# A change to a kernel

A Trainium2 kernel in raw Bass. Each change is traced through the code before it is run; then its result is given, and at the end why.

## The inputs

From the reference program:

~~~python
kernel_name = 'mk_adj_resnorm_d1_adj_256_44df92'
_drawn_inputs = setup_inputs
def setup_inputs(seed: int = 0):
    np.random.seed(seed)
    _w = jnp.asarray
    def _rec_inputs():
        import jax
        import jax.numpy as jnp
        _gk = jax.random.key(seed)
        x = -0.0005146 + 1 * jax.random.normal(jax.random.fold_in(_gk, 1), (8, 2048, 256), jnp.float32)
        _w = (1.0 + jnp.arange(2048, dtype=jnp.float32)) ** -0.5
        _w = _w / _w.mean()
        _pij = jnp.clip(0.015625 * _w[:, None] * _w[None, :], 0.0, 1.0)
        _a = jax.random.uniform(jax.random.fold_in(_gk, 2), (8, 2048, 2048)) < _pij
        adj = _a.astype(jnp.int32)
        return x, adj
    x, adj = _rec_inputs()
    def _L0_gnn_setup():
        import jax, jax.numpy as jnp
        import numpy as np
        B, N, C, OUT, S = (4, 2048, 256, 256, 25)
        DENSITY = 0.008
        key = jax.random.key(seed)
        kA, kX, kW = jax.random.split(key, 3)
        A = jax.random.bernoulli(kA, DENSITY, (B, N, N)).astype(jnp.int32)
        X = jax.random.normal(kX, (B, N, C), dtype=jnp.float32)
        W = jax.random.normal(kW, (2 * C, OUT), dtype=jnp.float32) * np.float32(1.0 / np.sqrt(2 * C))
        b = jnp.zeros((OUT,), dtype=jnp.float32)
        return {'A': A, 'X': X, 'W': W, 'b': b}
    _L0_gnn_all = _L0_gnn_setup()
    _L0_gnn_in = {k: v for k, v in _L0_gnn_all.items() if k in ('W', 'b', )}
    del _L0_gnn_all
    return {
        "x": x,
        "adj": adj,
        "L0_gnn_W": _L0_gnn_in["W"],
        "L0_gnn_b": _L0_gnn_in["b"],
    }
def setup_inputs(seed=0):
    import zlib
    import numpy as np
    out = dict(_drawn_inputs(seed))
    spreads = {'L0_gnn_b': (0.0, 0.1)}
    factors = {}
    for name, (base, spread) in spreads.items():
        noise = np.random.default_rng([zlib.crc32(name.encode()), seed]).standard_normal(out[name].shape)
        drawn = base * np.exp(spread * noise) if base else spread * noise
        out[name] = jnp.asarray(drawn.astype(out[name].dtype))
    for name, factor in factors.items():
        out[name] = (out[name] * factor).astype(out[name].dtype)
    return out
~~~

## The kernel

This version passes the check below.

~~~python
from contextlib import ExitStack
import concourse.bass as bass
from concourse import mybir
P = 128
S = 25
WINDOW = (2, 3, 4, 5, 5, 6)
LOW = len(WINDOW)
FAR = S - LOW
WORD = 8
TOP = 32
WORDS_KEPT = S + 1
CAND = WORDS_KEPT * WORD
SELF = 1024.0
PARTS = 3
BANK = 512
EPS = 1e-5
BIG = 3.4028234663852886e38
ALU = mybir.AluOpType
ACT = mybir.ActivationFunctionType
AX = mybir.AxisListType
BF16 = mybir.dt.bfloat16
F16 = mybir.dt.float16
F32 = mybir.dt.float32
I32 = mybir.dt.int32
def build(nc, x, adj, w, bias, out):
    B, N, C = x.shape
    OUT = w.shape[1]
    TILES = B * N // P
    PAIRS = TILES // 2
    PER_GRAPH = N // P
    PPG = PER_GRAPH // 2
    CHUNKS = N // P
    NW = N // WORD
    WPC = P // WORD
    CT = C // P
    KT = w.shape[0] // P
    WIN = max(WINDOW)
    HOTS = sum(WINDOW)
    HOT_AT = [sum(WINDOW[:q]) for q in range(LOW)]
    OFF = N + WORD
    assert TILES % 2 == 0 and PER_GRAPH % 2 == 0 and KT == 2 * CT
    assert 1 < WIN and WIN * P < SELF and N <= 2 * SELF
    x_rows = x.rearrange("b n c -> (b n) c")
    x_tiles = x.rearrange("b (t p) c -> (b t) p c", p=P)
    x_heads = x[:, 0:WIN * P, :].rearrange("b (c p) f -> b p c f", p=P)
    adj_tiles = adj.rearrange("b (t p) m -> (b t) p m", p=P)
    out_tiles = out.rearrange("b (t p) c -> (b t) p c", p=P)
    with ExitStack() as ctx:
        def sb(name, shape, dt):
            return ctx.enter_context(nc.sbuf_tensor(name, shape, dt))
        def ps(name, shape, dt):
            return ctx.enter_context(nc.psum_tensor(name, shape, dt))
        def sem(name):
            return ctx.enter_context(nc.semaphore(name))
        ident_b = sb("ident_b", [P, P], BF16)
        ident_f = sb("ident_f", [P, P], F32)
        ones_b = sb("ones_b", [P, P], BF16)
        before_b = sb("before_b", [P, P], BF16)
        pack_f = sb("pack_f", [P, WPC], F32)
        pack_tmp = sb("pack_tmp", [P, WPC, WORD], F32)
        pack = sb("pack", [P, WPC], BF16)
        word_rank = sb("word_rank", [P, NW], F32)
        bit_of = sb("bit_of", [P, WORDS_KEPT, WORD], I32)
        behind = sb("behind", [P, WORDS_KEPT, WORD], F32)
        row_base = sb("row_base", [P, PAIRS], F32)
        edge = sb("edge", [P, LOW], F32)
        ones_row = sb("ones_row", [1, P], F32)
        ones_col = sb("ones_col", [P, 1], F32)
        w_sb = sb("w_sb", [P, KT, OUT], F32)
        b_row = sb("b_row", [1, OUT], F32)
        eps_col = sb("eps_col", [P, 1], F32)
        adj_sb = sb("adj_sb", [P, 2, N], I32)
        x_sb = sb("x_sb", [P, 2, C], F32)
        sign = sb("sign", [P, 2, N], BF16)
        mask_t = sb("mask_t", [P, 2, N], BF16)
        rank = sb("rank", [P, 2, WIN * P], F16)
        hot = sb("hot", [P, 2, HOTS * P], BF16)
        got = sb("got", [P, 2, FAR, C], F32)
        index = sb("index", [P, 2, FAR], I32)
        index_low = sb("index_low", [P, 2, LOW], I32)
        flag = sb("flag", [1, 2], I32)
        low = sb("low", [P, 2], F32)
        high = sb("high", [P, 2], F32)
        agg = sb("agg", [P, 2, C], F32)
        h_t = sb("h_t", [P, 2, KT * P], F32)
        y = sb("y", [P, 2, OUT], F32)
        stat = sb("stat", [P, 2, 2], F32)
        std = sb("std", [P, 2], F32)
        rstd = sb("rstd", [P, 2], F32)
        shift = sb("shift", [P, 2], F32)
        result = sb("result", [P, 2, OUT], F32)
        got_low = sb("got_low", [P, LOW, C], F32)
        x_rest = sb("x_rest", [P, WIN, C], F32)
        parts_next = sb("parts_next", [P, WIN, PARTS, C], BF16)
        parts = sb("parts", [P, WIN, PARTS, C], BF16)
        ranked = sb("ranked", [P, NW], F32)
        key = sb("key", [P, NW], F32)
        word_top = sb("word_top", [P, TOP], F32)
        word_int = sb("word_int", [P, WORDS_KEPT], I32)
        word_at = sb("word_at", [P, WORDS_KEPT], I32)
        bits_on = sb("bits_on", [P, WORDS_KEPT, WORD], I32)
        score = sb("score", [P, WORDS_KEPT, WORD], F32)
        cand = sb("cand", [P, CAND], F32)
        top = sb("top", [P, TOP], F32)
        first = sb("first", [P, 1], F32)
        spare = sb("spare", [P, FAR], F32)
        empty_low = sb("empty_low", [P, LOW], F32)
        fill = sb("fill", [P, FAR], F32)
        chosen = sb("chosen", [P, FAR], F32)
        outside = sb("outside", [P, LOW], F32)
        over = sb("over", [P, LOW], F32)
        far_max = sb("far_max", [P, C], F32)
        low_max = sb("low_max", [P, C], F32)
        both_max = sb("both_max", [P, C], F32)
        halves = sb("halves", [P, 6], F32)
        turned_ps = ps("turned_ps", [P, N], BF16)
        rank_ps = turned_ps[:].bitcast(F32)
        bits_ps = ps("bits_ps", [P, BANK], F32)
        low_ps = ps("low_ps", [P, LOW, C], F32)
        ht_ps = ps("ht_ps", [P, KT * P], F32)
        layer_ps = ht_ps[:, 0:OUT]
        flag_ps = ht_ps[0:1, OUT:OUT + LOW]
        const_pool = sem("const_pool")
        const_vec = sem("const_vec")
        weights_in = sem("weights_in")
        adj_in = [sem(f"adj_in{i}") for i in range(2)]
        x_in = [sem(f"x_in{i}") for i in range(2)]
        sign_ready = sem("sign_ready")
        turned = sem("turned")
        mask_ready = sem("mask_ready")
        ranks_in_ps = sem("ranks_in_ps")
        rank_ready = sem("rank_ready")
        bits_ready = sem("bits_ready")
        bits_used = sem("bits_used")
        hot_ready = sem("hot_ready")
        index_ready = sem("index_ready")
        over_ready = sem("over_ready")
        flag_in_ps = sem("flag_in_ps")
        flag_ready = sem("flag_ready")
        far_begun = sem("far_begun")
        low_begun = sem("low_begun")
        flag_known = sem("flag_known")
        flag_seen = sem("flag_seen")
        gathered = [sem(f"gathered{i}") for i in range(2)]
        low_gathered = sem("low_gathered")
        low_settled = sem("low_settled")
        got_used = sem("got_used")
        low_ready = sem("low_ready")
        agg_ready = sem("agg_ready")
        ht_ready = sem("ht_ready")
        ht_moved = sem("ht_moved")
        layer_ready = sem("layer_ready")
        y_ready = sem("y_ready")
        stat_ready = sem("stat_ready")
        std_ready = sem("std_ready")
        scale_ready = sem("scale_ready")
        result_ready = sem("result_ready")
        stored = [sem(f"stored{i}") for i in range(2)]
        split_in = sem("split_in")
        part_ready = sem("part_ready")
        rest_ready = sem("rest_ready")
        parts_placed = sem("parts_placed")
        vec = sem("vec")
        CONST_FILLS = 11 + WORD + LOW
        CONST_POOL = CONST_FILLS + 4 + WORD
        block = ctx.enter_context(nc.Block())
        @block.sync
        def _(sp):
            def load_adj(t, i):
                sp.dma_start(adj_sb[:, i, :], adj_tiles[t]).then_inc(adj_in[i], 16)
            def load_x(t, i):
                sp.dma_start(x_sb[:, i, :], x_tiles[t]).then_inc(x_in[i], 16)
            def load_split(g):
                sp.dma_start(x_rest[:], x_heads[g]).then_inc(split_in, 16)
            def store(t, i):
                sp.dma_start(out_tiles[t], result[:, i, :]).then_inc(stored[i], 16)
            def step(j, i, first=False, last=False):
                if not last:
                    sp.wait_ge(sign_ready, 2 * j + i + 1)
                    load_adj(2 * j + (i + 2), i)
                if not first:
                    if not (last and i == 1):
                        sp.wait_ge(y_ready, 2 * j + i)
                        load_x(2 * j + (i + 1), 1 - i)
                    sp.wait_ge(result_ready, 2 * j + i)
                    store(2 * j + (i - 1), 1 - i)
            load_adj(0, 0)
            load_adj(1, 1)
            load_split(0)
            load_x(0, 0)
            load_x(1, 1)
            sp.dma_start(w_sb[:], w.rearrange("(k p) o -> p k o", p=P)).then_inc(weights_in, 16)
            sp.dma_start(b_row[:], bias.rearrange("(a o) -> a o", a=1)).then_inc(weights_in, 16)
            step(0, 0, first=True)
            sp.wait_ge(sign_ready, 2)
            load_adj(3, 1)
            sp.wait_ge(y_ready, 1)
            load_x(2, 0)
            sp.wait_ge(result_ready, 1)
            store(0, 0)
            with sp.Fori(1, PAIRS - 1) as j:
                with sp.If(j % PPG == PPG - 1):
                    sp.wait_ge(part_ready, PARTS * ((j + 1) // PPG))
                    load_split((j + 1) // PPG)
                step(j, 0)
                step(j, 1)
            step(PAIRS - 1, 0, last=True)
            step(PAIRS - 1, 1, last=True)
            sp.wait_ge(result_ready, TILES)
            store(TILES - 1, 1)
            for i in range(2):
                sp.wait_ge(stored[i], 16 * PAIRS)
        @block.gpsimd
        def _(pool):
            pool.memset(ident_b[:], 0.0).then_inc(const_pool, 1)
            pool.memset(ident_f[:], 0.0).then_inc(const_pool, 1)
            pool.memset(pack_tmp[:], 0.0).then_inc(const_pool, 1)
            pool.memset(ones_row[:], 1.0).then_inc(const_pool, 1)
            pool.memset(ones_col[:], 1.0).then_inc(const_pool, 1)
            pool.memset(ones_b[:], 1.0).then_inc(const_pool, 1)
            pool.memset(before_b[:], 1.0).then_inc(const_pool, 1)
            pool.memset(eps_col[:], EPS).then_inc(const_pool, 1)
            pool.iota(word_rank[:], pattern=[[-256, NW]], base=256 * NW, channel_multiplier=0,
                      allow_small_or_imprecise_dtypes=True).then_inc(const_pool, 1)
            pool.iota(behind[:], pattern=[[0, WORDS_KEPT], [-1, WORD]], base=WORD, channel_multiplier=0,
                      allow_small_or_imprecise_dtypes=True).then_inc(const_pool, 1)
            pool.iota(row_base[:].rearrange("p (b h) -> p b h", b=B), pattern=[[N, B], [0, PPG]],
                      base=OFF, channel_multiplier=0,
                      allow_small_or_imprecise_dtypes=True).then_inc(const_pool, 1)
            for c in range(WORD):
                pool.memset(bit_of[:, :, c], 1 << (WORD - 1 - c)).then_inc(const_pool, 1)
            for q in range(LOW):
                pool.memset(edge[:, q:q + 1], float(OFF - WINDOW[q] * P)).then_inc(const_pool, 1)
            pool.wait_ge(const_pool, CONST_FILLS)
            for m in (ident_b, ident_f):
                pool.affine_select(out=m[:], in_=m[:], compare_op=ALU.not_equal, fill=1.0, base=0,
                                   pattern=[[-1, P]], channel_multiplier=1).then_inc(const_pool, 1)
            pool.affine_select(out=before_b[:], in_=before_b[:], compare_op=ALU.is_gt, fill=0.0, base=0,
                               pattern=[[1, P]], channel_multiplier=-1).then_inc(const_pool, 1)
            for c in range(WORD):
                pool.affine_select(out=pack_tmp[:, :, c], in_=pack_tmp[:, :, c], compare_op=ALU.not_equal,
                                   fill=float(1 << (WORD - 1 - c)), base=-c, pattern=[[-WORD, WPC]],
                                   channel_multiplier=1).then_inc(const_pool, 1)
            pool.wait_ge(const_pool, CONST_POOL - 1)
            pool.affine_select(out=before_b[:], in_=before_b[:], compare_op=ALU.not_equal, fill=SELF, base=0,
                               pattern=[[-1, P]], channel_multiplier=1).then_inc(const_pool, 1)
            def gather(out, at, done):
                pool.indirect_dma_start(
                    out=out, out_offset=None, in_=x_rows,
                    in_offset=bass.IndirectOffsetOnAxis(ap=at, axis=0)).then_inc(done, 16)
            def step(j, i, used_before=True, reduced_before=True):
                pool.wait_ge(index_ready, 2 * j + i + 1)
                if used_before:
                    pool.wait_ge(got_used, 2 * j + i - 1)
                pool.sem_inc(far_begun, 1)
                for s in range(FAR):
                    gather(got[:, i, s, :], index[:, i, s:s + 1], gathered[i])
                pool.wait_ge(flag_ready, 2 * j + i + 1)
                pool.sem_inc(flag_known, 1)
                overflow = pool.value_load(flag[0:1, i:i + 1])
                with pool.If(overflow != 0):
                    if reduced_before:
                        pool.wait_ge(agg_ready, 2 * j + i)
                    pool.sem_inc(low_begun, 1)
                    for q in range(LOW):
                        gather(got_low[:, q, :], index_low[:, i, q:q + 1], low_gathered)
                    pool.drain()
                pool.sem_inc(low_settled, 1)
            step(0, 0, used_before=False, reduced_before=False)
            step(0, 1, used_before=False)
            with pool.Fori(1, PAIRS) as j:
                step(j, 0)
                step(j, 1)
        @block.scalar
        def _(act):
            def make_mask(j, i):
                act.wait_ge(adj_in[i], 16 * (j + 1))
                act.activation(sign[:, i, :], adj_sb[:, i, :], ACT.Sign).then_inc(sign_ready, 1)
            def move_mask(j, i):
                act.wait_ge(turned, 2 * j + i + 1)
                act.activation(mask_t[:, i, :], turned_ps[:], ACT.Square).then_inc(mask_ready, 1)
                act.wait_ge(ranks_in_ps, 2 * j + i + 1)
                act.activation(rank[:, i, :], rank_ps[:, 0:WIN * P], ACT.Copy).then_inc(rank_ready, 1)
            def move_h(j, i):
                act.wait_ge(ht_ready, 2 * j + i + 1)
                act.activation(h_t[:, i, :], ht_ps[:], ACT.Copy).then_inc(ht_moved, 1)
            def finish(j, i, stored_before=True):
                act.wait_ge(stat_ready, 2 * j + i + 1)
                act.activation(std[:, i:i + 1], stat[:, i, 1:2], ACT.Sqrt, bias=eps_col[:]).then_inc(std_ready, 1)
                if stored_before:
                    act.wait_ge(stored[i], 16 * j)
                act.wait_ge(scale_ready, 2 * j + i + 1)
                act.activation(result[:, i, :], y[:, i, :], ACT.Identity, bias=shift[:, i:i + 1],
                               scale=rstd[:, i:i + 1]).then_inc(result_ready, 1)
            def make_part(g, n):
                if n == 0:
                    act.wait_ge(split_in, 16 * (g + 1))
                else:
                    act.wait_ge(rest_ready, (PARTS - 1) * g + n)
                act.activation(parts_next[:, :, n, :], x_rest[:], ACT.Copy).then_inc(part_ready, 1)
            def place_parts(g, t=None):
                act.wait_ge(part_ready, PARTS * (g + 1))
                if t is not None:
                    act.wait_ge(low_ready, t)
                act.activation(parts[:], parts_next[:], ACT.Copy).then_inc(parts_placed, 1)
            act.wait_ge(const_pool, CONST_FILLS)
            for i in range(2):
                make_mask(0, i)
                move_mask(0, i)
            for n in range(PARTS):
                make_part(0, n)
            place_parts(0)
            def step(j, i, first=False, last=False, stored_before=True):
                if not last:
                    make_mask(j + 1, i)
                if not first:
                    finish(j - 1 + i, 1 - i, stored_before)
                if not last:
                    move_mask(j + 1, i)
                move_h(j, i)
            step(0, 0, first=True)
            step(0, 1, stored_before=False)
            step(1, 0, stored_before=False)
            step(1, 1)
            with act.Fori(2, PAIRS - 1) as j:
                with act.If(j % PPG == 0):
                    place_parts(j // PPG, 2 * j)
                with act.If(j % PPG == PPG - 1):
                    make_part((j + 1) // PPG, 0)
                step(j, 0)
                with act.If(j % PPG == PPG - 1):
                    make_part((j + 1) // PPG, 1)
                step(j, 1)
                with act.If(j % PPG == PPG - 1):
                    make_part((j + 1) // PPG, 2)
            step(PAIRS - 1, 0, last=True)
            step(PAIRS - 1, 1, last=True)
            finish(PAIRS - 1, 1)
        @block.tensor
        def _(pe):
            def prepare(j, i, first=False):
                pe.wait_ge(sign_ready, 2 * j + i + 1)
                if not first:
                    pe.wait_ge(rank_ready, 2 * j + i)
                for c in range(CHUNKS):
                    mm = pe.transpose(turned_ps[:, c * P:(c + 1) * P], sign[:, i, c * P:(c + 1) * P], ident_b[:])
                mm.then_inc(turned, 1)
                pe.wait_ge(mask_ready, 2 * j + i + 1)
                for a in range(0, WIN, BANK // P):
                    b = min(a + BANK // P, WIN)
                    pe.matmul(rank_ps[:, a * P:b * P], before_b[:], mask_t[:, i, a * P:b * P],
                              start=True, stop=False, skip_group_check=True)
                    for c in range(b - 1):
                        to = max(a, c + 1)
                        mm = pe.matmul(rank_ps[:, to * P:b * P].rearrange("p (c r) -> p c r", r=P), ones_b[:],
                                       mask_t[:, i, None, c * P:(c + 1) * P].to_broadcast([P, b - to, P]),
                                       start=False, stop=(c == b - 2), skip_group_check=True)
                mm.then_inc(ranks_in_ps, 1)
                if not first:
                    pe.wait_ge(bits_used, 2 * j + i)
                for c in range(CHUNKS):
                    mm = pe.matmul(bits_ps[:, c * WPC:(c + 1) * WPC], mask_t[:, i, c * P:(c + 1) * P],
                                   pack[:], start=True, stop=True)
                mm.then_inc(bits_ready, 1)
            def fetch_low(j, i, g, first=False):
                pe.wait_ge(hot_ready, 2 * j + i + 1)
                pe.wait_ge(parts_placed, g + 1)
                if not first:
                    pe.wait_ge(agg_ready, 2 * j + i)
                for q in range(LOW):
                    for c in range(WINDOW[q]):
                        at = (HOT_AT[q] + c) * P
                        for n in range(PARTS):
                            mm = pe.matmul(low_ps[:, q, :], hot[:, i, at:at + P], parts[:, c, n, :],
                                           start=(c == 0 and n == 0), stop=(c == WINDOW[q] - 1 and n == PARTS - 1),
                                           skip_group_check=True)
                mm.then_inc(low_ready, 1)
            def sum_over(j, i, bank_used=True):
                pe.wait_ge(over_ready, 2 * j + i + 1)
                if bank_used:
                    pe.wait_ge(y_ready, 2 * j + i - 1)
                pe.matmul(flag_ps, ones_col[:], over[:], start=True, stop=True,
                          skip_group_check=True).then_inc(flag_in_ps, 1)
            def layer(j, i, first=False):
                pe.wait_ge(x_in[i], 16 * (j + 1))
                if not first:
                    pe.wait_ge(y_ready, 2 * j + i)
                pe.wait_ge(agg_ready, 2 * j + i + 1)
                for c in range(CT):
                    pe.transpose(ht_ps[:, c * P:(c + 1) * P], x_sb[:, i, c * P:(c + 1) * P], ident_f[:])
                for c in range(CT):
                    mm = pe.transpose(ht_ps[:, (CT + c) * P:(CT + c + 1) * P], agg[:, i, c * P:(c + 1) * P],
                                      ident_f[:])
                mm.then_inc(ht_ready, 1)
                pe.wait_ge(ht_moved, 2 * j + i + 1)
                pe.matmul(layer_ps, ones_row[:], b_row[:], start=True, stop=False)
                for k in range(KT):
                    mm = pe.matmul(layer_ps, h_t[:, i, k * P:(k + 1) * P], w_sb[:, k, :],
                                   start=False, stop=(k == KT - 1))
                mm.then_inc(layer_ready, 1)
            pe.wait_ge(const_pool, CONST_POOL)
            pe.wait_ge(const_vec, 2)
            prepare(0, 0, first=True)
            prepare(0, 1)
            sum_over(0, 0, bank_used=False)
            fetch_low(0, 0, 0, first=True)
            prepare(1, 0)
            sum_over(0, 1, bank_used=False)
            pe.wait_ge(weights_in, 32)
            layer(0, 0, first=True)
            fetch_low(0, 1, 0)
            prepare(1, 1)
            sum_over(1, 0)
            layer(0, 1)
            with pe.Fori(1, PAIRS - 1) as j:
                fetch_low(j, 0, j // PPG)
                prepare(j + 1, 0)
                sum_over(j, 1)
                layer(j, 0)
                fetch_low(j, 1, j // PPG)
                prepare(j + 1, 1)
                sum_over(j + 1, 0)
                layer(j, 1)
            fetch_low(PAIRS - 1, 0, B - 1)
            sum_over(PAIRS - 1, 1)
            layer(PAIRS - 1, 0)
            fetch_low(PAIRS - 1, 1, B - 1)
            layer(PAIRS - 1, 1)
        @block.vector
        def _(dve):
            links = [0]
            def link(ins):
                ins.then_inc(vec, 1)
                links[0] += 1
                dve.wait_ge(vec, links[0])
            def restart():
                dve.sem_clear(vec)
                links[0] = 0
            def top_of(values, best):
                for r in range(0, TOP, 8):
                    link(dve.max(best[:, r:r + 8], values))
                    if r + 8 < TOP:
                        link(dve.match_replace(values, best[:, r:r + 8], values, 0.0))
            def find(j, i):
                dve.wait_ge(bits_ready, 2 * j + i + 1)
                link(dve.scalar_tensor_tensor(ranked[:], bits_ps[:, 0:NW], 0.0, word_rank[:], ALU.is_gt, ALU.mult))
                link(dve.tensor_tensor(key[:], ranked[:], bits_ps[:, 0:NW], ALU.add))
                dve.engine_nop().then_inc(bits_used, 1)
                top_of(key[:], word_top)
                link(dve.tensor_copy(word_int[:], word_top[:, 0:WORDS_KEPT]))
                link(dve.tensor_scalar(word_at[:], word_int[:], 8, 3, ALU.logical_shift_right,
                                       ALU.logical_shift_left))
                dve.tensor_tensor(bits_on[:], word_int[:, :, None].to_broadcast([P, WORDS_KEPT, WORD]),
                                  bit_of[:], ALU.bitwise_and)
                link(dve.tensor_tensor(score[:], word_at[:, :, None].to_broadcast([P, WORDS_KEPT, WORD]),
                                       behind[:], ALU.add))
                link(dve.scalar_tensor_tensor(cand[:], bits_on[:].rearrange("p a b -> p (a b)"), 0.0,
                                              score[:].rearrange("p a b -> p (a b)"), ALU.is_gt, ALU.mult))
                top_of(cand[:], top)
                link(dve.tensor_tensor(outside[:], top[:, 0:LOW], edge[:], ALU.is_le))
                dve.tensor_tensor(over[:], outside[:], top[:, S - 1:S - 1 - LOW:-1],
                                  ALU.mult).then_inc(over_ready, 1)
                dve.tensor_scalar(low[:, i:i + 1], top[:, S:S + 1], 0.0, -BIG, ALU.is_gt, ALU.mult)
                dve.tensor_scalar(high[:, i:i + 1], top[:, 0:1], 0.0, BIG, ALU.is_gt, ALU.mult)
                link(dve.tensor_scalar_max(first[:], top[:, 0:1], float(WORD + 1)))
                link(dve.tensor_scalar(empty_low[:], top[:, 0:LOW], 0.0, first[:], ALU.is_equal, ALU.mult))
                dve.tensor_copy(spare[:, 0:FAR - LOW], first[:].to_broadcast([P, FAR - LOW]))
                link(dve.tensor_tensor(spare[:, FAR - 1:FAR - 1 - LOW:-1], empty_low[:], top[:, 0:LOW], ALU.add))
                base = row_base[:, bass.ds(j, 1)]
                dve.tensor_scalar(index_low[:, i, :], spare[:, FAR - LOW:FAR], -1.0, base, ALU.mult, ALU.add)
                link(dve.scalar_tensor_tensor(fill[:], top[:, LOW:S], 0.0, spare[:], ALU.is_equal, ALU.mult))
                link(dve.tensor_tensor(chosen[:], fill[:], top[:, LOW:S], ALU.add))
                dve.tensor_scalar(index[:, i, :], chosen[:], -1.0, base, ALU.mult, ALU.add).then_inc(index_ready, 1)
                dve.wait_ge(rank_ready, 2 * j + i + 1)
                for q in range(LOW):
                    ins = dve.tensor_scalar(hot[:, i, HOT_AT[q] * P:(HOT_AT[q] + WINDOW[q]) * P],
                                            rank[:, i, 0:WINDOW[q] * P], SELF + q, None, ALU.is_equal)
                ins.then_inc(hot_ready, 1)
            def take_flag(j, i):
                dve.wait_ge(flag_in_ps, 2 * j + i + 1)
                dve.tensor_reduce(flag[:, i:i + 1], flag_ps, AX.X, ALU.max).then_inc(flag_ready, 1)
            def reduce(j, i, follow=None):
                dve.wait_ge(flag_ready, 2 * j + i + 1)
                dve.sem_inc(flag_seen, 1)
                overflow = dve.value_load(flag[0:1, i:i + 1])
                dve.wait_ge(gathered[i], 16 * FAR * (j + 1))
                dve.tensor_reduce(far_max[:], got[:, i, :, :].rearrange("p k c -> p c k"), AX.X,
                                  ALU.max).then_inc(got_used, 1)
                if follow:
                    take_flag(*follow)
                with dve.If(overflow != 0):
                    dve.wait_ge(low_settled, 2 * j + i + 1)
                    dve.wait_ge(low_ready, 2 * j + i + 1)
                    dve.tensor_reduce(low_max[:], got_low[:].rearrange("p q c -> p c q"), AX.X, ALU.max)
                with dve.If(overflow == 0):
                    dve.wait_ge(low_ready, 2 * j + i + 1)
                    dve.tensor_reduce(low_max[:], low_ps[:].rearrange("p q c -> p c q"), AX.X, ALU.max)
                link(dve.engine_nop())
                link(dve.tensor_tensor(both_max[:], far_max[:], low_max[:], ALU.max))
                dve.tensor_scalar(agg[:, i, :], both_max[:], low[:, i:i + 1], high[:, i:i + 1],
                                  ALU.max, ALU.min).then_inc(agg_ready, 1)
            def finish(j, i):
                dve.wait_ge(layer_ready, 2 * j + i + 1)
                dve.scalar_tensor_tensor(y[:, i, :], layer_ps, 0.0, x_sb[:, i, :], ALU.max,
                                         ALU.add).then_inc(y_ready, 1)
                dve.wait_ge(y_ready, 2 * j + i + 1)
                link(dve.bn_stats(halves[:], y[:, i, :]))
                dve.bn_aggr(stat[:, i, :], halves[:]).then_inc(stat_ready, 1)
                dve.wait_ge(std_ready, 2 * j + i + 1)
                link(dve.reciprocal(rstd[:, i:i + 1], std[:, i:i + 1]))
                dve.scalar_tensor_tensor(shift[:, i:i + 1], stat[:, i, 0:1], -1.0, rstd[:, i:i + 1],
                                         ALU.mult, ALU.mult).then_inc(scale_ready, 1)
            def take_off(g, n):
                dve.wait_ge(part_ready, PARTS * g + n + 1)
                dve.tensor_tensor(x_rest[:], x_rest[:], parts_next[:, :, n, :], ALU.subtract).then_inc(rest_ready, 1)
            dve.wait_ge(const_pool, CONST_POOL)
            dve.tensor_reduce(pack_f[:], pack_tmp[:], AX.X, ALU.add).then_inc(const_vec, 1)
            dve.wait_ge(const_vec, 1)
            dve.tensor_copy(pack[:], pack_f[:]).then_inc(const_vec, 1)
            find(0, 0)
            take_off(0, 0)
            take_off(0, 1)
            take_flag(0, 0)
            find(0, 1)
            reduce(0, 0, (0, 1))
            find(1, 0)
            finish(0, 0)
            reduce(0, 1, (1, 0))
            restart()
            with dve.Fori(1, PAIRS - 1) as j:
                find(j, 1)
                finish(j - 1, 1)
                with dve.If(j % PPG == PPG - 1):
                    take_off((j + 1) // PPG, 0)
                reduce(j, 0, (j, 1))
                find(j + 1, 0)
                finish(j, 0)
                with dve.If(j % PPG == PPG - 1):
                    take_off((j + 1) // PPG, 1)
                reduce(j, 1, (j + 1, 0))
                restart()
            find(PAIRS - 1, 1)
            finish(PAIRS - 2, 1)
            reduce(PAIRS - 1, 0, (PAIRS - 1, 1))
            finish(PAIRS - 1, 0)
            reduce(PAIRS - 1, 1)
            finish(PAIRS - 1, 1)
_INS = ["x", "adj", "L0_gnn_W", "L0_gnn_b"]
def kernel(**inputs):
    import numpy as np
    import concourse.bacc as bacc
    from concourse.bass_utils import run_bass_kernel_spmd
    nc = bacc.Bacc("TRN2", target_bir_lowering=False, num_devices=1)
    arrays, args = {}, []
    for name in _INS:
        a = np.ascontiguousarray(inputs[name])
        arrays[f"in_{name}"] = a
        args.append(nc.dram_tensor(f"in_{name}", a.shape, mybir.dt.from_np(a.dtype), kind="ExternalInput").ap())
    out = nc.dram_tensor("out", inputs["x"].shape, F32, kind="ExternalOutput").ap()
    build(nc, *args, out)
    return run_bass_kernel_spmd(nc, [arrays], core_ids=[0]).results[0]["out"]
~~~

## The check

Each version is built for the chip and then run in the instruction-level simulator with its race detector on. The run must end, and the outputs must be finite and agree with the reference within bounds. A version can fail by a data race, a semaphore race, a deadlock, NaN or inf, wrong values, a read of memory that it has not written, or a refusal by the build. The simulator fills memory that was never written with NaN and refuses most reads of bytes that still belong to an earlier tile.

## Change 1, to the kernel above

~~~diff
--- before.py
+++ after.py
@@ -6,6 +6,7 @@
 WINDOW = (2, 3, 4, 5, 5, 6)
 LOW = len(WINDOW)
 FAR = S - LOW
+EARLY = FAR // 2 + 1
 WORD = 8
 TOP = 32
 WORDS_KEPT = S + 1
@@ -39,6 +40,7 @@
     HOT_AT = [sum(WINDOW[:q]) for q in range(LOW)]
     OFF = N + WORD
     assert TILES % 2 == 0 and PER_GRAPH % 2 == 0 and KT == 2 * CT
+    assert LOW == 6
     assert 1 < WIN and WIN * P < SELF and N <= 2 * SELF
     x_rows = x.rearrange("b n c -> (b n) c")
     x_tiles = x.rearrange("b (t p) c -> (b t) p c", p=P)
@@ -75,7 +77,7 @@
         mask_t = sb("mask_t", [P, 2, N], BF16)
         rank = sb("rank", [P, 2, WIN * P], F16)
         hot = sb("hot", [P, 2, HOTS * P], BF16)
-        got = sb("got", [P, 2, FAR, C], F32)
+        got = sb("got", [P, 2, FAR + 2, C], F32)
         index = sb("index", [P, 2, FAR], I32)
         index_low = sb("index_low", [P, 2, LOW], I32)
         flag = sb("flag", [1, 2], I32)
@@ -109,17 +111,15 @@
         chosen = sb("chosen", [P, FAR], F32)
         outside = sb("outside", [P, LOW], F32)
         over = sb("over", [P, LOW], F32)
-        far_max = sb("far_max", [P, C], F32)
-        low_max = sb("low_max", [P, C], F32)
-        both_max = sb("both_max", [P, C], F32)
+        all_max = sb("all_max", [P, C], F32)
         halves = sb("halves", [P, 6], F32)
         turned_ps = ps("turned_ps", [P, N], BF16)
         rank_ps = turned_ps[:].bitcast(F32)
         bits_ps = ps("bits_ps", [P, BANK], F32)
+        flag_ps = bits_ps[0:1, NW:NW + LOW]
         low_ps = ps("low_ps", [P, LOW, C], F32)
         ht_ps = ps("ht_ps", [P, KT * P], F32)
         layer_ps = ht_ps[:, 0:OUT]
-        flag_ps = ht_ps[0:1, OUT:OUT + LOW]
         const_pool = sem("const_pool")
         const_vec = sem("const_vec")
         weights_in = sem("weights_in")
@@ -141,7 +141,7 @@
         low_begun = sem("low_begun")
         flag_known = sem("flag_known")
         flag_seen = sem("flag_seen")
-        gathered = [sem(f"gathered{i}") for i in range(2)]
+        gathered = [[sem(f"gathered{i}_{part}") for part in ("early", "late")] for i in range(2)]
         low_gathered = sem("low_gathered")
         low_settled = sem("low_settled")
         got_used = sem("got_used")
@@ -254,7 +254,7 @@
                     pool.wait_ge(got_used, 2 * j + i - 1)
                 pool.sem_inc(far_begun, 1)
                 for s in range(FAR):
-                    gather(got[:, i, s, :], index[:, i, s:s + 1], gathered[i])
+                    gather(got[:, i, s, :], index[:, i, s:s + 1], gathered[i][s >= EARLY])
                 pool.wait_ge(flag_ready, 2 * j + i + 1)
                 pool.sem_inc(flag_known, 1)
                 overflow = pool.value_load(flag[0:1, i:i + 1])
@@ -375,10 +375,9 @@
                                            start=(c == 0 and n == 0), stop=(c == WINDOW[q] - 1 and n == PARTS - 1),
                                            skip_group_check=True)
                 mm.then_inc(low_ready, 1)
-            def sum_over(j, i, bank_used=True):
+            def sum_over(j, i):
                 pe.wait_ge(over_ready, 2 * j + i + 1)
-                if bank_used:
-                    pe.wait_ge(y_ready, 2 * j + i - 1)
+                pe.wait_ge(bits_used, 2 * j + i + 1)
                 pe.matmul(flag_ps, ones_col[:], over[:], start=True, stop=True,
                           skip_group_check=True).then_inc(flag_in_ps, 1)
             def layer(j, i, first=False):
@@ -402,10 +401,10 @@
             pe.wait_ge(const_vec, 2)
             prepare(0, 0, first=True)
             prepare(0, 1)
-            sum_over(0, 0, bank_used=False)
+            sum_over(0, 0)
             fetch_low(0, 0, 0, first=True)
             prepare(1, 0)
-            sum_over(0, 1, bank_used=False)
+            sum_over(0, 1)
             pe.wait_ge(weights_in, 32)
             layer(0, 0, first=True)
             fetch_low(0, 1, 0)
@@ -428,86 +427,141 @@
             layer(PAIRS - 1, 1)
         @block.vector
         def _(dve):
-            links = [0]
-            def link(ins):
+            marks = [0]
+            def mark(ins):
                 ins.then_inc(vec, 1)
-                links[0] += 1
-                dve.wait_ge(vec, links[0])
+                marks[0] += 1
+                return marks[0]
+            def after(mark):
+                dve.wait_ge(vec, mark)
             def restart():
+                after(marks[0])
                 dve.sem_clear(vec)
-                links[0] = 0
-            def top_of(values, best):
-                for r in range(0, TOP, 8):
-                    link(dve.max(best[:, r:r + 8], values))
-                    if r + 8 < TOP:
-                        link(dve.match_replace(values, best[:, r:r + 8], values, 0.0))
-            def find(j, i):
+                marks[0] = 0
+            def find(j, i, flag_before=True, done=None):
+                dj, di = done or (None, None)
+                def one_hot(q):
+                    return dve.tensor_scalar(hot[:, i, HOT_AT[q] * P:(HOT_AT[q] + WINDOW[q]) * P],
+                                             rank[:, i, 0:WINDOW[q] * P], SELF + q, None, ALU.is_equal)
                 dve.wait_ge(bits_ready, 2 * j + i + 1)
-                link(dve.scalar_tensor_tensor(ranked[:], bits_ps[:, 0:NW], 0.0, word_rank[:], ALU.is_gt, ALU.mult))
-                link(dve.tensor_tensor(key[:], ranked[:], bits_ps[:, 0:NW], ALU.add))
+                m = mark(dve.scalar_tensor_tensor(ranked[:], bits_ps[:, 0:NW], 0.0, word_rank[:], ALU.is_gt,
+                                                  ALU.mult))
+                if flag_before:
+                    dve.wait_ge(flag_in_ps, 2 * j + i)
+                    dve.tensor_reduce(flag[:, 1 - i:2 - i], flag_ps, AX.X, ALU.max).then_inc(flag_ready, 1)
+                after(m)
+                m = mark(dve.tensor_tensor(key[:], ranked[:], bits_ps[:, 0:NW], ALU.add))
                 dve.engine_nop().then_inc(bits_used, 1)
-                top_of(key[:], word_top)
-                link(dve.tensor_copy(word_int[:], word_top[:, 0:WORDS_KEPT]))
-                link(dve.tensor_scalar(word_at[:], word_int[:], 8, 3, ALU.logical_shift_right,
-                                       ALU.logical_shift_left))
+                if done:
+                    dve.wait_ge(layer_ready, 2 * dj + di + 1)
+                    dve.scalar_tensor_tensor(y[:, di, :], layer_ps, 0.0, x_sb[:, di, :], ALU.max,
+                                             ALU.add).then_inc(y_ready, 1)
+                after(m)
+                m = mark(dve.max(word_top[:, 0:8], key[:]))
+                if done:
+                    dve.wait_ge(y_ready, 2 * dj + di + 1)
+                    n = mark(dve.bn_stats(halves[:], y[:, di, :]))
+                after(m)
+                m = mark(dve.match_replace(key[:], word_top[:, 0:8], key[:], 0.0))
+                if done:
+                    after(n)
+                    dve.bn_aggr(stat[:, di, :], halves[:]).then_inc(stat_ready, 1)
+                after(m)
+                m = mark(dve.max(word_top[:, 8:16], key[:]))
+                dve.wait_ge(rank_ready, 2 * j + i + 1)
+                one_hot(0)
+                after(m)
+                m = mark(dve.match_replace(key[:], word_top[:, 8:16], key[:], 0.0))
+                one_hot(1)
+                after(m)
+                m = mark(dve.max(word_top[:, 16:24], key[:]))
+                if done:
+                    dve.wait_ge(std_ready, 2 * dj + di + 1)
+                    n = mark(dve.reciprocal(rstd[:, di:di + 1], std[:, di:di + 1]))
+                after(m)
+                m = mark(dve.match_replace(key[:], word_top[:, 16:24], key[:], 0.0))
+                if done:
+                    after(n)
+                    dve.scalar_tensor_tensor(shift[:, di:di + 1], stat[:, di, 0:1], -1.0, rstd[:, di:di + 1],
+                                             ALU.mult, ALU.mult).then_inc(scale_ready, 1)
+                after(m)
+                m = mark(dve.max(word_top[:, 24:32], key[:]))
+                one_hot(2)
+                after(m)
+                m = mark(dve.tensor_copy(word_int[:], word_top[:, 0:WORDS_KEPT]))
+                one_hot(3)
+                after(m)
+                m = mark(dve.tensor_scalar(word_at[:], word_int[:], 8, 3, ALU.logical_shift_right,
+                                           ALU.logical_shift_left))
                 dve.tensor_tensor(bits_on[:], word_int[:, :, None].to_broadcast([P, WORDS_KEPT, WORD]),
                                   bit_of[:], ALU.bitwise_and)
-                link(dve.tensor_tensor(score[:], word_at[:, :, None].to_broadcast([P, WORDS_KEPT, WORD]),
-                                       behind[:], ALU.add))
-                link(dve.scalar_tensor_tensor(cand[:], bits_on[:].rearrange("p a b -> p (a b)"), 0.0,
-                                              score[:].rearrange("p a b -> p (a b)"), ALU.is_gt, ALU.mult))
-                top_of(cand[:], top)
-                link(dve.tensor_tensor(outside[:], top[:, 0:LOW], edge[:], ALU.is_le))
+                after(m)
+                m = mark(dve.tensor_tensor(score[:], word_at[:, :, None].to_broadcast([P, WORDS_KEPT, WORD]),
+                                           behind[:], ALU.add))
+                one_hot(4)
+                after(m)
+                m = mark(dve.scalar_tensor_tensor(cand[:], bits_on[:].rearrange("p a b -> p (a b)"), 0.0,
+                                                  score[:].rearrange("p a b -> p (a b)"), ALU.is_gt, ALU.mult))
+                one_hot(5).then_inc(hot_ready, 1)
+                for r in range(0, TOP, 8):
+                    within = cand[:, 0:min((r + 8) * WORD, CAND)]
+                    after(m)
+                    m = mark(dve.max(top[:, r:r + 8], within))
+                    if r + 8 < TOP:
+                        after(m)
+                        m = mark(dve.match_replace(within, top[:, r:r + 8], within, 0.0))
+                n = mark(dve.tensor_scalar_max(first[:], top[:, 0:1], float(WORD + 1)))
+                m = mark(dve.tensor_tensor(outside[:], top[:, 0:LOW], edge[:], ALU.is_le))
+                after(n)
+                n = mark(dve.tensor_scalar(empty_low[:], top[:, 0:LOW], 0.0, first[:], ALU.is_equal, ALU.mult))
+                dve.tensor_copy(spare[:, 0:FAR - LOW], first[:].to_broadcast([P, FAR - LOW]))
+                after(n)
+                n = mark(dve.tensor_tensor(spare[:, FAR - 1:FAR - 1 - LOW:-1], empty_low[:], top[:, 0:LOW],
+                                           ALU.add))
+                after(m)
                 dve.tensor_tensor(over[:], outside[:], top[:, S - 1:S - 1 - LOW:-1],
                                   ALU.mult).then_inc(over_ready, 1)
-                dve.tensor_scalar(low[:, i:i + 1], top[:, S:S + 1], 0.0, -BIG, ALU.is_gt, ALU.mult)
-                dve.tensor_scalar(high[:, i:i + 1], top[:, 0:1], 0.0, BIG, ALU.is_gt, ALU.mult)
-                link(dve.tensor_scalar_max(first[:], top[:, 0:1], float(WORD + 1)))
-                link(dve.tensor_scalar(empty_low[:], top[:, 0:LOW], 0.0, first[:], ALU.is_equal, ALU.mult))
-                dve.tensor_copy(spare[:, 0:FAR - LOW], first[:].to_broadcast([P, FAR - LOW]))
-                link(dve.tensor_tensor(spare[:, FAR - 1:FAR - 1 - LOW:-1], empty_low[:], top[:, 0:LOW], ALU.add))
+                after(n)
+                n = mark(dve.scalar_tensor_tensor(fill[:], top[:, LOW:S], 0.0, spare[:], ALU.is_equal, ALU.mult))
                 base = row_base[:, bass.ds(j, 1)]
                 dve.tensor_scalar(index_low[:, i, :], spare[:, FAR - LOW:FAR], -1.0, base, ALU.mult, ALU.add)
-                link(dve.scalar_tensor_tensor(fill[:], top[:, LOW:S], 0.0, spare[:], ALU.is_equal, ALU.mult))
-                link(dve.tensor_tensor(chosen[:], fill[:], top[:, LOW:S], ALU.add))
+                after(n)
+                n = mark(dve.tensor_tensor(chosen[:], fill[:], top[:, LOW:S], ALU.add))
+                dve.tensor_scalar(low[:, i:i + 1], top[:, S:S + 1], 0.0, -BIG, ALU.is_gt, ALU.mult)
+                after(n)
                 dve.tensor_scalar(index[:, i, :], chosen[:], -1.0, base, ALU.mult, ALU.add).then_inc(index_ready, 1)
-                dve.wait_ge(rank_ready, 2 * j + i + 1)
-                for q in range(LOW):
-                    ins = dve.tensor_scalar(hot[:, i, HOT_AT[q] * P:(HOT_AT[q] + WINDOW[q]) * P],
-                                            rank[:, i, 0:WINDOW[q] * P], SELF + q, None, ALU.is_equal)
-                ins.then_inc(hot_ready, 1)
-            def take_flag(j, i):
-                dve.wait_ge(flag_in_ps, 2 * j + i + 1)
-                dve.tensor_reduce(flag[:, i:i + 1], flag_ps, AX.X, ALU.max).then_inc(flag_ready, 1)
-            def reduce(j, i, follow=None):
+                dve.tensor_scalar(high[:, i:i + 1], top[:, 0:1], 0.0, BIG, ALU.is_gt, ALU.mult)
+            def reduce(j, i):
                 dve.wait_ge(flag_ready, 2 * j + i + 1)
                 dve.sem_inc(flag_seen, 1)
                 overflow = dve.value_load(flag[0:1, i:i + 1])
-                dve.wait_ge(gathered[i], 16 * FAR * (j + 1))
-                dve.tensor_reduce(far_max[:], got[:, i, :, :].rearrange("p k c -> p c k"), AX.X,
-                                  ALU.max).then_inc(got_used, 1)
-                if follow:
-                    take_flag(*follow)
+                def most(a, b, into):
+                    return dve.tensor_reduce(into, got[:, i, a:b, :].rearrange("p k c -> p c k"), AX.X, ALU.max)
+                dve.wait_ge(gathered[i][0], 16 * EARLY * (j + 1))
+                most(0, EARLY, got[:, i, FAR, :])
                 with dve.If(overflow != 0):
                     dve.wait_ge(low_settled, 2 * j + i + 1)
                     dve.wait_ge(low_ready, 2 * j + i + 1)
-                    dve.tensor_reduce(low_max[:], got_low[:].rearrange("p q c -> p c q"), AX.X, ALU.max)
+                    dve.tensor_reduce(got[:, i, FAR + 1, :], got_low[:].rearrange("p q c -> p c q"), AX.X, ALU.max)
                 with dve.If(overflow == 0):
                     dve.wait_ge(low_ready, 2 * j + i + 1)
-                    dve.tensor_reduce(low_max[:], low_ps[:].rearrange("p q c -> p c q"), AX.X, ALU.max)
-                link(dve.engine_nop())
-                link(dve.tensor_tensor(both_max[:], far_max[:], low_max[:], ALU.max))
-                dve.tensor_scalar(agg[:, i, :], both_max[:], low[:, i:i + 1], high[:, i:i + 1],
+                    dve.tensor_reduce(got[:, i, FAR + 1, :], low_ps[:].rearrange("p q c -> p c q"), AX.X, ALU.max)
+                m = mark(dve.engine_nop())
+                after(m)
+                dve.wait_ge(gathered[i][1], 16 * (FAR - EARLY) * (j + 1))
+                most(EARLY, FAR + 2, all_max[:]).then_inc(got_used, 1)
+                dve.wait_ge(got_used, 2 * j + i + 1)
+                dve.tensor_scalar(agg[:, i, :], all_max[:], low[:, i:i + 1], high[:, i:i + 1],
                                   ALU.max, ALU.min).then_inc(agg_ready, 1)
             def finish(j, i):
                 dve.wait_ge(layer_ready, 2 * j + i + 1)
                 dve.scalar_tensor_tensor(y[:, i, :], layer_ps, 0.0, x_sb[:, i, :], ALU.max,
                                          ALU.add).then_inc(y_ready, 1)
                 dve.wait_ge(y_ready, 2 * j + i + 1)
-                link(dve.bn_stats(halves[:], y[:, i, :]))
+                after(mark(dve.bn_stats(halves[:], y[:, i, :])))
                 dve.bn_aggr(stat[:, i, :], halves[:]).then_inc(stat_ready, 1)
                 dve.wait_ge(std_ready, 2 * j + i + 1)
-                link(dve.reciprocal(rstd[:, i:i + 1], std[:, i:i + 1]))
+                after(mark(dve.reciprocal(rstd[:, i:i + 1], std[:, i:i + 1])))
                 dve.scalar_tensor_tensor(shift[:, i:i + 1], stat[:, i, 0:1], -1.0, rstd[:, i:i + 1],
                                          ALU.mult, ALU.mult).then_inc(scale_ready, 1)
             def take_off(g, n):
@@ -517,31 +571,28 @@
             dve.tensor_reduce(pack_f[:], pack_tmp[:], AX.X, ALU.add).then_inc(const_vec, 1)
             dve.wait_ge(const_vec, 1)
             dve.tensor_copy(pack[:], pack_f[:]).then_inc(const_vec, 1)
-            find(0, 0)
+            find(0, 0, flag_before=False)
             take_off(0, 0)
             take_off(0, 1)
-            take_flag(0, 0)
             find(0, 1)
-            reduce(0, 0, (0, 1))
-            find(1, 0)
-            finish(0, 0)
-            reduce(0, 1, (1, 0))
+            reduce(0, 0)
+            find(1, 0, done=(0, 0))
+            reduce(0, 1)
             restart()
             with dve.Fori(1, PAIRS - 1) as j:
-                find(j, 1)
-                finish(j - 1, 1)
+                find(j, 1, done=(j - 1, 1))
                 with dve.If(j % PPG == PPG - 1):
                     take_off((j + 1) // PPG, 0)
-                reduce(j, 0, (j, 1))
-                find(j + 1, 0)
-                finish(j, 0)
+                reduce(j, 0)
+                find(j + 1, 0, done=(j, 0))
                 with dve.If(j % PPG == PPG - 1):
                     take_off((j + 1) // PPG, 1)
-                reduce(j, 1, (j + 1, 0))
+                reduce(j, 1)
                 restart()
-            find(PAIRS - 1, 1)
-            finish(PAIRS - 2, 1)
-            reduce(PAIRS - 1, 0, (PAIRS - 1, 1))
+            find(PAIRS - 1, 1, done=(PAIRS - 2, 1))
+            reduce(PAIRS - 1, 0)
+            dve.wait_ge(flag_in_ps, TILES)
+            dve.tensor_reduce(flag[:, 1:2], flag_ps, AX.X, ALU.max).then_inc(flag_ready, 1)
             finish(PAIRS - 1, 0)
             reduce(PAIRS - 1, 1)
             finish(PAIRS - 1, 1)
~~~

### Trace

1. Hunks in order.
- `EARLY = FAR // 2 + 1` = 10 (FAR = 19); `assert LOW == 6` holds.
- `got` grows to [P,2,21,C]; `far_max`, `low_max`, `both_max` become `all_max`.
- `flag_ps` moves from `ht_ps` to `bits_ps[0:1, 256:262]`, the bank of the bits (columns 0:256).
- `gathered` becomes four semaphores; gathers 0..9 count on early, 10..18 on late.
- `sum_over` waits on `bits_used >= t+1` in place of `y_ready` (t = 2j+i).
- DVE: `link` splits into `mark`/`after`; `find` absorbs `take_flag`, `finish` and the one-hots; `reduce` stages partial maxima in `got` slots 19 and 20; the call list changes.

2. Orders kept. PE: prepare(0), prepare(1), sum_over(0), fetch_low(0), prepare(2), sum_over(1), layer(0), fetch_low(1), prepare(3), sum_over(2), layer(1), and in general fetch_low(t), prepare(t+2), sum_over(t+1), layer(t). DVE: find(0), find(1), reduce(0), find(2, done 0), reduce(1), find(3, done 1), reduce(2), and so on. find(t) takes flag t-1 by waiting on `flag_in_ps >= t`.

3. Deadlock?
- sum_over(0) needs `over_ready >= 1` and `bits_used >= 1`, both given by find(0).
- find(1) needs `bits_ready >= 2` and `flag_in_ps >= 1`, given by prepare(1) and sum_over(0).
- find(2) needs `flag_in_ps >= 2`. sum_over(1) sits behind fetch_low(0) (`hot_ready >= 1`, `parts_placed`, fed by take_off after find(0)) and prepare(2) (`bits_used >= 2`, from find(1)).
- find(2) then waits on `layer_ready >= 1`. layer(0) needs `agg_ready >= 1` from reduce(0), which is earlier, and move_h(0) on ACT, behind move_mask(2).
- `std_ready >= 1`: ACT's step(0,1) runs make_mask(3), then finish(0), whose Sqrt needs only `stat_ready >= 1`, given before that wait.
- Middle, find(65, done 63): sum_over(64) precedes layer(63) on PE, which needs reduce(63), already issued.
- End: find(127) takes flag 126, and the added `flag_in_ps >= TILES` reduce gives `flag_ready` 128. sum_over(127) follows fetch_low(126), which needs `agg_ready >= 126` from reduce(125).

Every wait is fed by an instruction issued earlier in its chain.

4. The shared bank, against the DVE reads of the bits. The Trainium skill, PSUM — Partial Sum Buffer, states that two engines on one bank and quadrant at once collide even at disjoint columns. Partition 0 of the flag shares quadrant 0 with the bits.
- prepare(t+1) writes the bits after `bits_used >= t+1` and raises `bits_ready` to t+2.
- sum_over(t) comes next on PE. Its waits are `over_ready >= t+1` and `bits_used >= t+1`, both raised by find(t).
- find(t+1) starts on `bits_ready >= t+2` and at once issues `scalar_tensor_tensor(ranked[:], bits_ps[:, 0:NW], ...)`. The `flag_in_ps` wait comes only after that instruction.

Question: does anything order the flag matmul of tile t against the `ranked` read of tile t+1?
- PE to DVE: the read waits only for the bits matmuls; the flag matmul raises `flag_in_ps`, waited on one line later.
- DVE to PE: `bits_used` reaches t+2 only after `key`, which follows the `flag_in_ps >= t+1` wait. sum_over(t) waits for t+1, not t+2.

With t = 0: sum_over(0) waits for `over_ready >= 1`, raised near the end of find(0). Seven short DVE ops and two `take_off` subtractions later, find(1) reads the bank, `bits_ready` being 2 already. The matmul probably finishes earlier in time, but no semaphore connects the two. For t = 1, `bits_ready` reaches 3 at the end of prepare(2). That releases find(2)'s `ranked` read at the moment PE issues sum_over(1), whose waits were met in find(1). The PE write and the DVE read then fall on the same bank and quadrant together, and this repeats for every tile. This is a PSUM bank conflict. In the old code the flag lived in the `ht_ps` bank, away from this read.

5. The other accesses to that bank.
- The `key` read follows the `flag_in_ps` wait, so it comes after the flag matmul.
- The flag reduce of t-1 precedes the `engine_nop` that raises `bits_used` to t+1, which prepare(t+1) and sum_over(t) both wait for. The reduce itself carries only `flag_ready`, so its completion rests on DVE queue order. An engine nop does reach the engine.
- `start=True` on the flag matmul clears written-bits, not data, and each bits matmul is a single `start=True, stop=True`, so the values survive.

6. `over` reuse. find(t+1) rewrites `over` after `flag_in_ps >= t+1`, which is raised by the matmul that reads it. Closed by that wait.

7. `flag` slot reuse. Flag t-1 overwrites slot 1-i, last holding flag t-3. DVE loaded it in reduce(t-3). Pool loaded it in step(t-3). find(t) follows reduce(t-2), which waited on the gathers of t-2, issued by Pool after that `value_load`. The order runs through `gathered`.

8. `got` staging.
- Early wait 16·10·(j+1) = 160 at j=0; late wait 16·9·(j+1) = 144; 10080+160 = 10240 and 9216 at j=63. Each equals all increments issued, since the next gathers for slot i wait on `got_used`.
- Slot 19 is written by `most(0, EARLY, ...)` and slot 20 by one of the two branches, before `most(10, 21, all_max)`. The marked nop and `after(m)` stand between.
- `got_used >= t+1` orders the read of `all_max`. Gathers never touch slots 19 and 20.
- SBUF grows by 2·2·1024 − 2·1024 = 2 KiB per partition, which is small.

9. Same-engine reads in `find`.
- `first` and `outside` read `top` right after the last `max(top[:, 24:32])` with no `after(m)`, but only columns 0:6, written three rounds earlier and waited on.
- `over` reads columns 24..19. `after(n)` on `first`, a mark later than that max, precedes it.
- `bits_on` reads `word_int` after its `after(m)`, and `cand` follows the wait on `score`, issued after `bits_on`.
- `fill` follows `after(n)` on the `spare` write.
- `restart` now waits for the last mark before the clear, and marks in the loop body restart from 0 on each trip.

10. Values. Words are sorted by rank and each kept word has at least one set bit, so the best r+8 candidates lie in the first r+8 words. `within` (64, 128, 192, 208 columns) loses none. The one-hots write `hot[:, i]` for tile t after reduce(t-2), which waited on `low_ready >= t-1`, so fetch_low(t-2) has finished reading it.

11. Weighing. No deadlock, count error or wrong value was found. The one fault is step 4: the flag matmul into `bits_ps` is unordered against the `ranked` read of the next tile, from the first pair on, and the two coincide from sum_over(1). The bytes are disjoint, so a pass remains possible if only addresses are compared. The forecast is a PSUM bank conflict reported as a data race.

Verdict before the run: it fails with a data race (chance of passing: 24 in 100).

### Result

The version failed with a data race.

~~~text
PsumBankConflict: PSUM bank conflict (core 0): DVE READ(bits_ps) and the earlier PE WRITE(bits_ps) both use PSUM bank 2, partitions 0-31, and nothing orders them: the earlier instruction is PE instruction #85 and engine DVE is only synchronized with PE instructions through #84.
Prior Instruction I-882 :  PE Matmult wait:S[bits_used]>=1 out=[dt.float32@bits_ps_set+256:[[512, 1], [1, 6]]] in=[dt.float32@over_set:[[6, 128], [1, 6]], dt.float32@ones_col_set:[[1, 128], [1, 1]]] start_tensor_calc=True stop_tensor_calc=True tile_size=(128, 32) tile_position=(0, 0)  update:S[flag_in_ps]++1
Current Instruction I-1732 : DVE TensorScalarPtr wait:S[bits_ready]>=2 out=[dt.float32@ranked_set:[[256, 128], [1, 256]]] in=[dt.float32@bits_ps_set:[[512, 128], [1, 256]], 0, dt.float32@word_rank_set:[[256, 128], [1, 256]]] op0=AluOpType.is_gt reverse0=False op1=AluOpType.mult reverse1=False apply_transpose=False is_tensor_scalar_addr=False is_scalar_tensor_tensor=True is_tensor_tensor_scan=False negate_second_output=False  update:S[vec]++1
~~~

## Trying a fix

Step 4 found it: DVE I-1732, the `ranked` read in find(0, 1), waits only for `bits_ready` >= 2, covering PE through #84; sum_over(0) is #85, I-882. The existing `flag_in_ps` wait must precede that read. This keeps the flag in `bits_ps`.

~~~diff
--- before.py
+++ after.py
@@ -445,8 +445,9 @@
                                              rank[:, i, 0:WINDOW[q] * P], SELF + q, None, ALU.is_equal)
                 dve.wait_ge(bits_ready, 2 * j + i + 1)
+                if flag_before:
+                    dve.wait_ge(flag_in_ps, 2 * j + i)
                 m = mark(dve.scalar_tensor_tensor(ranked[:], bits_ps[:, 0:NW], 0.0, word_rank[:], ALU.is_gt,
                                                   ALU.mult))
                 if flag_before:
-                    dve.wait_ge(flag_in_ps, 2 * j + i)
                     dve.tensor_reduce(flag[:, 1 - i:2 - i], flag_ps, AX.X, ALU.max).then_inc(flag_ready, 1)
                 after(m)
~~~

Every read of the bank in find(t) now follows the flag matmul of t-1, and sum_over(t) still waits for `bits_used` >= t+1. No deadlock is added: DVE already waited for the same count one instruction later, and the `ranked` read feeds no PE wait before that point. No count or size changes. What remains is a hidden fault, chiefly the unmarked flag reduce and `key` read covered only by the `engine_nop`; a pass is likely. Chance of passing: 87 in 100.

The patched version passed the check.

The run confirms that this pair was the only fault the check reports; the patched version was not run on a chip. The patch cures it, and gives up only running the `ranked` read before the flag matmul. The forecast calls the `key` read unmarked, but the line is `m = mark(dve.tensor_tensor(key[:], ...`; what is missing is a wait on that mark before the `engine_nop`.

## Why change 1 failed

The deciding rule is in the Trainium skill, PSUM — Partial Sum Buffer, and the check applies it too: accesses of two engines to one bank and quadrant must be ordered, even at disjoint columns. Before the change `flag_ps` lay in the `ht_ps` bank, so `bits_ready` covered every PE write to the bits bank before this read. A chip could be harmed too if the two accesses overlap in time (not run): that page reports error 1004 and mostly wrong data for colliding readers.

The trace in hindsight. The forecast of the trace was right, and step 4 decided it, with the same pair and the same waits as the message. Three details are false, and none moves the verdict. Step 1 says that `find` absorbs the one-hots; they already stood at the end of the old `find`, and the change only spreads them through it. Step 4 counts seven DVE ops after `over_ready` in `find(0)`; the code has six (`fill`, `index_low`, `chosen`, `low`, `index`, `high`). Step 10 says that each kept word has a set bit; a row with fewer than 26 nonempty words also keeps empty ones, whose key and candidates are 0 and sort last, so its conclusion stands. The result settles the doubt of step 11: the checker compares bank and quadrant, not only addresses. Step 5 rested the flag reduce's completion on DVE queue order before the `engine_nop`; the patched version keeps those lines, so the checker accepts them, which settles nothing about the chip. The claim in step 4 that the two accesses coincide in time from tile 1 on is not shown by the run.

To carry over. When a PSUM view moves into a bank that another engine reads or writes, list every access to that bank and quadrant, disjoint columns included, and check that each one of another engine is ordered before or after the new write. Where it is to come after, the wait on the new write must stand before it, not only before the read of the new columns.
